# A change to a kernel

A Trainium2 kernel in raw Bass. Each change is traced through the code before it is run; then its result is given, and at the end why.

## The inputs

From the reference program:

~~~python
kernel_name = 'mk_cond_resid_d2_seqx_r2_0ec298'
_drawn_inputs = setup_inputs
def setup_inputs(seed: int=0):
    np.random.seed(seed)
    _w = jnp.asarray
    def _rec_inputs():
        import jax
        import jax.numpy as jnp
        _rk = jax.random.key(seed)
        x = -7.109e-05 + 0.9999 * jax.random.normal(jax.random.fold_in(_rk, 1), (32, 128, 2048), jnp.float32)
        _lenS = 128 - jax.random.randint(jax.random.fold_in(_rk, 7), (32,), 0, max(1, 128 // 4) + 1, jnp.int32)
        _lenS2 = 128 - jax.random.randint(jax.random.fold_in(_rk, 8), (32,), 0, max(1, 128 // 4) + 1, jnp.int32)
        itok_B_0_15 = jax.random.randint(jax.random.fold_in(_rk, 11), (32,), 0, 16, jnp.int32)
        itok_B_0_7 = jax.random.randint(jax.random.fold_in(_rk, 12), (32,), 0, 8, jnp.int32)
        return (x, itok_B_0_15, itok_B_0_7)
    x, itok_B_0_15, itok_B_0_7 = _rec_inputs()
    def _L0_cond_setup():
        import jax, jax.numpy as jnp
        import numpy as np
        B, C, T = (64, 128, 2048)
        S, D = (16, 128)
        key = jax.random.key(seed)
        k1, k2, k3 = jax.random.split(key, 3)
        x = jax.random.normal(k1, (B, C, T), dtype=jnp.float32)
        condition = jax.random.randint(k2, (B,), 0, S, dtype=jnp.int64)
        bound = float(np.sqrt(6.0 / C))
        weights = jax.random.uniform(k3, (S, C, D), dtype=jnp.float32, minval=-bound, maxval=bound)
        return {'x': x, 'condition': condition, 'weights': weights}
    _L0_cond_all = _L0_cond_setup()
    _L0_cond_in = {k: v for k, v in _L0_cond_all.items() if k in ('weights',)}
    del _L0_cond_all
    def _L1_cond_setup():
        import jax, jax.numpy as jnp
        import numpy as np
        TOP_K = 2
        LANG_BIAS = 5.0
        SCALING = 32.0 / 16.0
        LANGUAGE_PAD_ID = -1
        key = jax.random.key(seed)
        ks = jax.random.split(key, 6)
        B, T, D, O, E, R = (4, 1024, 2048, 2048, 8, 16)
        x = jax.random.normal(ks[0], (B, T, D), dtype=jnp.float32)
        language_ids = jax.random.randint(ks[1], (B,), 0, E).astype(jnp.int64)
        W = jax.random.normal(ks[2], (O, D), dtype=jnp.float32) * (1.0 / np.sqrt(D))
        Wr = jax.random.normal(ks[3], (E, D), dtype=jnp.float32) * (1.0 / np.sqrt(D))
        A = jax.random.normal(ks[4], (E, R, D), dtype=jnp.float32) * (1.0 / np.sqrt(D))
        Bm = jax.random.normal(ks[5], (O, R), dtype=jnp.float32) * 0.0
        Bm = jnp.broadcast_to(Bm, (E, O, R)) + jax.random.normal(ks[5], (E, O, R), dtype=jnp.float32) * 0.02
        return {'x': x, 'language_ids': language_ids, 'W': W, 'Wr': Wr, 'A': A, 'B': Bm}
    _L1_cond_all = _L1_cond_setup()
    _L1_cond_in = {k: v for k, v in _L1_cond_all.items() if k in ('W', 'Wr', 'A', 'B')}
    del _L1_cond_all
    return {'x': x, 'itok_B_0_15': itok_B_0_15, 'itok_B_0_7': itok_B_0_7, 'L0_cond_weights': _L0_cond_in['weights'], 'L1_cond_W': _L1_cond_in['W'], 'L1_cond_Wr': _L1_cond_in['Wr'], 'L1_cond_A': _L1_cond_in['A'], 'L1_cond_B': _L1_cond_in['B']}
def setup_inputs(seed=0):
    import zlib
    import numpy as np
    out = dict(_drawn_inputs(seed))
    spreads = {}
    factors = {}
    for name, (base, spread) in spreads.items():
        noise = np.random.default_rng([zlib.crc32(name.encode()), seed]).standard_normal(out[name].shape)
        drawn = base * np.exp(spread * noise) if base else spread * noise
        out[name] = jnp.asarray(drawn.astype(out[name].dtype))
    for name, factor in factors.items():
        out[name] = (out[name] * factor).astype(out[name].dtype)
    return out
~~~

## The kernel

This version passes the check below.

~~~python
from contextlib import ExitStack
import concourse.bass as bass
from concourse import mybir
ALU = mybir.AluOpType
ACT = mybir.ActivationFunctionType
AX = mybir.AxisListType
F32 = mybir.dt.float32
F16 = mybir.dt.float16
I32 = mybir.dt.int32
P = 128
NQ = 512
TOP = 2.0 ** 14
LEAST = 2.0 ** -40
X1_DOWN = 1.0 / (2 * P * TOP)
EXPONENT = 0x7F800000
LANG_BIAS = 5.0
SCALING = 2.0
W_STEPS = 5
X_STEPS = 7
TURN_AT = 10
ROUTE_STEPS = 18
def cond_resid_kernel(nc, x, cond, lang, w0, wT, wrT, aT, bT, out):
    B, C, D = x.shape
    S = w0.shape[0]
    O = wT.shape[1]
    E = wrT.shape[1]
    ER = aT.shape[1]
    R = ER // E
    K = D // P
    NO = O // NQ
    RA = ER + E
    GROUP = NQ // P
    NG = K // GROUP
    HALF = 2
    assert C == P and ER == P and D == O and K == 4 * NO and B % 2 == 0 and B >= 6 and E == 8
    WR, A, BT = NO, NO + 1, NO + 2
    NW = NO + 3
    with ExitStack() as ctx:
        def sb(name, shape, dt):
            return ctx.enter_context(nc.sbuf_tensor(name, shape, dt))
        def sem(name):
            return ctx.enter_context(nc.semaphore(name))
        def bank(name):
            return ctx.enter_context(nc.psum_tensor(name, [P, NQ], F32))
        w_words = sb("w_words", [P, NO, K, NQ], F32)
        w_parts = w_words[:].bitcast(F16).rearrange("p o k (h n) -> p o k h n", h=2)
        ra_parts = sb("ra_parts", [P, K, 2, RA], F16)
        wr_words = sb("wr_words", [P, K, E], F32)
        b_parts = sb("b_parts", [P, NO, 2, NQ], F16)
        x_in = sb("x_in", [P, D], F32)
        wc_in = sb("wc_in", [P, P], F32)
        wc = sb("wc", [P, P], F32)
        x_parts = sb("x_parts", [P, 2, D], F16)
        wc_parts = sb("wc_parts", [P, 2, P], F16)
        spots = sb("spots", [P, 2, HALF, NQ], F32)
        x1_parts = sb("x1_parts", [P, 2, 2, K, P], F16)
        out_sb = sb("out_sb", [P, 2, D], F32)
        ident = sb("ident", [P, P], F32)
        ra = sb("ra", [P, RA], F32)
        chosen = sb("chosen", [P, E, R], F32)
        gated = sb("gated", [P, P], F32)
        gated_parts = sb("gated_parts", [P, 2, P], F16)
        ids = sb("ids", [P, 2, B], I32)
        lang_f = sb("lang_f", [P, B], F32)
        expert_no = sb("expert_no", [P, E], F32)
        tie_key = sb("tie_key", [P, E], F32)
        bias = sb("bias", [P, B, E], F32)
        w_max = sb("w_max", [P, NO, K // GROUP], F32)
        w_top = sb("w_top", [P, NW], F32)
        w_all = sb("w_all", [P, NW], F32)
        w_pow = sb("w_pow", [P, NW], F32)
        w_inv = sb("w_inv", [P, NW], F32)
        w_scale = sb("w_scale", [P, NW], F32)
        w_back = sb("w_back", [P, NW], F32)
        x_top = sb("x_top", [P, 2], F32)
        x_all = sb("x_all", [P, 2], F32)
        x_pow = sb("x_pow", [P, 2], F32)
        x_scale = sb("x_scale", [P, 2], F32)
        x_back = sb("x_back", [P, 2], F32)
        pair_back = sb("pair_back", [P, 2, NW], F32)
        back = sb("back", [P, 2, NW], F32)
        rt = sb("rt", [P, 6, E], F32)
        rs = sb("rs", [P, 8], F32)
        lora_back = sb("lora_back", [P, 2], F32)
        pool_scratch = sb("pool_scratch", [P, 1], F32)
        sums = [bank(f"sums{i}") for i in range(2)]
        lora = [bank(f"lora{i}") for i in range(2)]
        raw = [bank(f"raw{i}") for i in range(2)]
        ps_ra = bank("ps_ra")
        ps_g = bank("ps_g")
        LAST = NO - 1
        w_at = [w_words[:, min(o + 1, LAST)] for o in range(NO)]
        a_words = x1_parts[:, 1].rearrange("p h k n -> p (h k n)").bitcast(F32).rearrange("p (k n) -> p k n", n=ER)
        b_words = out_sb[:, 0, :].rearrange("p (o n) -> p o n", n=NQ)
        pieces = [(a_words, ra_parts[:, :, 0, 0:ER], ra_parts[:, :, 1, 0:ER], A, None),
                  (wr_words[:], ra_parts[:, :, 0, ER:RA], ra_parts[:, :, 1, ER:RA], WR, None)]
        ra_done = len(pieces)
        first_w = []
        early = [NG - 1] + list(range(NG - 1))
        split_order = [list(range(K // HALF)) for _ in range(NO)]
        split_order[LAST - 1] = [g * GROUP // HALF + i for g in early for i in range(GROUP // HALF)]
        for o in range(NO):
            first_w.append(len(pieces))
            for h in split_order[o]:
                ks = slice(h * HALF, (h + 1) * HALF)
                pieces.append((w_at[o][:, ks, :], w_parts[:, o, ks, 0, :], w_parts[:, o, ks, 1, :], o,
                               spots[:, h % 2] if o == LAST else None))
            if o == 0:
                first_b = len(pieces)
                pieces.append((b_words, b_parts[:, :, 0, :], b_parts[:, :, 1, :], BT, None))
                b_done = len(pieces)
        in_place = first_w[LAST]
        per_w = K // HALF
        w_done = [first_w[o] + per_w for o in range(NO)]
        small = [A, WR, BT]
        turn_of = {c: n for n, c in enumerate([A, WR, 0, BT, 1, 2, 3])}
        bounds = [A, (0, 1), WR, (0, 0), (0, 3), BT, (1, 0), (1, 1), (1, 2), (1, 3), (2, 0), (2, 1), (3, 0),
                  (3, 2)]
        bound_at = {what: n + 1 for n, what in enumerate(bounds)}
        def last_bound(o):
            return max(bound_at[what] for what in bounds if what not in small and what[0] == o)
        ids_in = sem("ids_in")
        a_in = sem("a_in")
        wr_in = sem("wr_in")
        b_in = sem("b_in")
        w_in = [[sem(f"w_in{o}_{g}") for g in range(NG)] for o in range(NO)]
        x_loaded = sem("x_loaded")
        stored = [sem(f"stored{u}") for u in range(2)]
        zeroed = sem("zeroed")
        consts_made = sem("consts_made")
        diagonal_in = sem("diagonal_in")
        bias_step = sem("bias_step")
        bound_in = sem("bound_in")
        w_part_max = sem("w_part_max")
        top_found = sem("top_found")
        top_shared = sem("top_shared")
        w_step = sem("w_step")
        scaled_in = sem("scaled_in")
        w_high_in = sem("w_high_in")
        w_low_in = sem("w_low_in")
        x_top_found = sem("x_top_found")
        x_top_shared = sem("x_top_shared")
        x_step = sem("x_step")
        x_high_in = sem("x_high_in")
        x_low_in = sem("x_low_in")
        raw_filled = sem("raw_filled")
        x1_high_in = sem("x1_high_in")
        x1_low_in = sem("x1_low_in")
        back_in = sem("back_in")
        pair_back_in = sem("pair_back_in")
        ra_filled = sem("ra_filled")
        ra_low_out = sem("ra_low_out")
        route_step = sem("route_step")
        exp_in = sem("exp_in")
        gated_in = sem("gated_in")
        gated_turned = sem("gated_turned")
        gated_high_in = sem("gated_high_in")
        gated_low_in = sem("gated_low_in")
        lora_filled = sem("lora_filled")
        lora_drained = sem("lora_drained")
        sums_filled = sem("sums_filled")
        sums_drained = sem("sums_drained")
        block = ctx.enter_context(nc.Block())
        wT_dram = wT.rearrange("(k p) (o n) -> p o k n", p=P, n=NQ)
        x_halves = [slice(0, D // 2), slice(D // 2, D)]
        LOOP = (2, B // 2 - 1)
        def known(b, below):
            return isinstance(b, int) and b < below
        @block.sync
        def _(sp):
            def load_matrix(b):
                which = sp.value_load(ids[0:1, 0, bass.ds(b, 1)], min_val=0, max_val=S - 1)
                sp.dma_start(wc_in[:], w0[bass.ds(which, 1), :, :].rearrange("a c t -> (a c) t")
                             ).then_inc(x_loaded, 16)
            def load(b):
                sp.wait_ge(x_low_in, b * 3)
                sp.dma_start(x_in[:], x[bass.ds(b, 1), :, :].rearrange("a c t -> (a c) t")
                             ).then_inc(x_loaded, 16)
                load_matrix(b)
            def store(b, u, cols, m):
                sp.wait_ge(sums_drained, m)
                sp.dma_start(out[bass.ds(b, 1), :, cols].rearrange("a c t -> (a c) t"),
                             out_sb[:, u, cols]).then_inc(stored[u], 16)
            def load_w(o, gs=range(NG)):
                for n, g in enumerate(gs):
                    ks = slice(g * GROUP, (g + 1) * GROUP)
                    if o == LAST:
                        sp.wait_ge(w_low_in, first_w[o - 1] + (n + 1) * GROUP // HALF)
                    sp.dma_start(w_at[o][:, ks, :], wT_dram[:, o, ks, :]).then_inc(w_in[o][g], 16)
            front, back_cols = slice(0, LAST * NQ), slice(LAST * NQ, O)
            sp.dma_start(x_in[:], x[0]).then_inc(x_loaded, 16)
            sp.dma_start(ids[:, 0, :], cond.rearrange("(a b) -> a b", a=1).to_broadcast([P, B])).then_inc(ids_in, 16)
            sp.dma_start(ids[:, 1, :], lang.rearrange("(a b) -> a b", a=1).to_broadcast([P, B])).then_inc(ids_in, 16)
            sp.dma_start(a_words, aT.rearrange("(k p) n -> p k n", p=P)).then_inc(a_in, 16)
            sp.wait_ge(ids_in, 32)
            load_matrix(0)
            load_w(0, [1])
            sp.dma_start(wr_words[:], wrT.rearrange("(k p) n -> p k n", p=P)).then_inc(wr_in, 16)
            load_w(0, [0, 2, 3])
            load(1)
            sp.dma_start(out_sb[:, 0, :], bT).then_inc(b_in, 16)
            for o in range(1, NO):
                if o == LAST:
                    load(2)
                load_w(o, early if o == LAST else range(NG))
            load(3)
            for u in range(2):
                store(u, u, front, 2 * LAST)
            for u in range(2):
                store(u, u, back_cols, 2 * LAST + u + 1)
            def batch(b, u, loads):
                if loads:
                    load(b + 2)
                store(b, u, front, b * NO + LAST)
                store(b, u, back_cols, b * NO + NO)
            batch(2, 0, True)
            batch(3, 1, True)
            with sp.Fori(*LOOP) as pair:
                for u in range(2):
                    batch(pair * 2 + u, u, True)
            batch(B - 2, 0, False)
            batch(B - 1, 1, False)
            for u in range(2):
                sp.wait_ge(stored[u], 16 * B)
        @block.gpsimd
        def _(pool):
            def share(found, value, all_, top, shared):
                pool.wait_ge(found, value)
                nc.gpsimd.tensor_tensor(pool_scratch[:], expert_no[:, 0:1], expert_no[:, 0:1], ALU.add)
                nc.gpsimd.partition_all_reduce(all_, top, P, bass.bass_isa.ReduceOp.max).then_inc(shared, 1)
            def share_w(c, after=None):
                if after is not None:
                    pool.wait_ge(*after)
                col = slice(c, c + 1)
                found = (bound_in, bound_at[c]) if c in small else (top_found, c + 1)
                share(*found, w_all[:, col], w_top[:, col], top_shared)
            def share_x(b, after=None):
                if after is not None:
                    pool.wait_ge(*after)
                share(x_top_found, b + 1, x_all[:], x_top[:], x_top_shared)
            def add_diagonal(o):
                pool.wait_ge(w_in[o][o], 16)
                for g in range(GROUP):
                    spot = w_at[o][:, o * GROUP + g, g * P:(g + 1) * P]
                    ins = nc.gpsimd.tensor_tensor(spot, spot, ident[:], ALU.add)
                ins.then_inc(diagonal_in, 1)
            nc.gpsimd.memset(ident[:], 0.0).then_inc(zeroed, 1)
            nc.gpsimd.iota(expert_no[:], [[1, E]], base=0, channel_multiplier=0,
                           allow_small_or_imprecise_dtypes=True).then_inc(consts_made, 1)
            pool.wait_ge(zeroed, 1)
            nc.gpsimd.affine_select(out=ident[:], in_=ident[:], compare_op=ALU.not_equal, fill=1.0, base=0,
                                    pattern=[[-1, P]], channel_multiplier=1).then_inc(consts_made, 1)
            pool.wait_ge(consts_made, 2)
            share_w(A)
            share_x(0, (top_shared, 1))
            add_diagonal(0)
            share_w(WR, (x_top_shared, 1))
            share_w(0, (top_shared, 2))
            share_x(1, (top_shared, 3))
            share_w(BT, (x_top_shared, 2))
            add_diagonal(1)
            share_w(1, (top_shared, 4))
            add_diagonal(2)
            share_w(2, (top_shared, 5))
            share_x(2, (top_shared, 6))
            add_diagonal(3)
            share_w(3, (x_top_shared, 3))
            share_x(3, (top_shared, 7))
            for b in (2, 3):
                share_x(b + 2)
            with pool.Fori(*LOOP) as pair:
                for u in range(2):
                    share_x(pair * 2 + (u + 2))
        @block.tensor
        def _(pe):
            def layer0(b, gs=range(NG)):
                for g in gs:
                    if g in (gs[0], NG // 2):
                        pe.wait_ge(x_low_in, b * 3 + (2 + g // (NG // 2)))
                    if not known(b * NG + g, 2):
                        pe.wait_ge(x1_low_in, b * NG + (g - 1))
                    for j in range(GROUP):
                        k = g * GROUP + j
                        for left, right in ((0, 0), (0, 1), (1, 0)):
                            mm = nc.tensor.matmul(raw[g % 2][:, j * P:(j + 1) * P],
                                                  x_parts[:, left, k * P:(k + 1) * P], wc_parts[:, right, :],
                                                  start=(left + right == 0), stop=(left == 1))
                    mm.then_inc(raw_filled, 1)
            def ra_products(b, u):
                for k in range(K):
                    if known(b, 2) and k % GROUP == 0:
                        pe.wait_ge(x1_low_in, b * NG + k // GROUP + 1)
                    nc.tensor.matmul(ps_ra[:, 0:2 * RA], x1_parts[:, u, 0, k, :],
                                     ra_parts[:, k, :, :].rearrange("p h n -> p (h n)"), start=(k == 0), stop=False,
                                     skip_group_check=True)
                    mm = nc.tensor.matmul(ps_ra[:, 0:RA], x1_parts[:, u, 1, k, :], ra_parts[:, k, 0, :],
                                          start=False, stop=(k == K - 1), skip_group_check=True)
                return mm
            def products(bank, n, parts, u, ks=range(K), piece=None):
                for k in ks:
                    if piece is not None and k % HALF == 0:
                        pe.wait_ge(w_low_in, piece[k // HALF])
                    for left, right in ((0, 0), (0, 1), (1, 0)):
                        mm = nc.tensor.matmul(bank[:, 0:n], x1_parts[:, u, left, k, :], parts(k, right),
                                              start=(k == 0 and left + right == 0),
                                              stop=(k == K - 1 and left == 1))
                return mm
            def route(b, u):
                if known(b, 1):
                    pe.wait_ge(w_low_in, ra_done)
                else:
                    pe.wait_ge(route_step, (b - 1) * ROUTE_STEPS + 1)
                if not known(b, 2):
                    pe.wait_ge(x1_low_in, b * NG + NG)
                ra_products(b, u).then_inc(ra_filled, 1)
            def sums_block(u, o, m, between={}):
                piece = None
                if known(m, 2 * NO) and m == 2 * o:
                    piece = [first_w[o] + split_order[o].index(h) + 1 for h in range(per_w)]
                if not known(m, 2):
                    pe.wait_ge(sums_drained, m - 1)
                bank = sums[(m if isinstance(m, int) else o) % 2]
                parts = lambda k, part: w_parts[:, o, k, part, :]
                k = 0
                for at in sorted(between):
                    products(bank, NQ, parts, u, range(k, at), piece)
                    between[at]()
                    k = at
                products(bank, NQ, parts, u, range(k, K), piece).then_inc(sums_filled, 1)
            def turn_gated(b):
                pe.wait_ge(gated_in, b + 1)
                if not known(b, 1):
                    pe.wait_ge(gated_low_in, b)
                nc.tensor.transpose(ps_g[:, 0:P], gated[:], ident[:]).then_inc(gated_turned, 1)
            def lora_product(b, js=range(NO)):
                pe.wait_ge(gated_high_in, b + 1)
                pe.wait_ge(gated_low_in, b + 1)
                if known(b, 1):
                    pe.wait_ge(w_low_in, b_done)
                for j in js:
                    if not known(b * NO + j, 2):
                        pe.wait_ge(lora_drained, b * NO + (j - 1))
                    for left, right in ((0, 0), (0, 1), (1, 0)):
                        mm = nc.tensor.matmul(lora[j % 2][:], gated_parts[:, left, :], b_parts[:, j, right, :],
                                              start=(left + right == 0), stop=(left == 1))
                    mm.then_inc(lora_filled, 1)
            def batch(b, u, ahead):
                route(b, u)
                sums_block(u, 0, b * NO, {TURN_AT: lambda: turn_gated(b)})
                for h in range(2):
                    lora_product(b, range(2 * h, 2 * h + 2))
                    if ahead:
                        layer0(b + 1, range(2 * h, 2 * h + 2))
                for o in range(1, NO):
                    sums_block(u, o, b * NO + o)
            layer0(0)
            route(0, 0)
            sums_block(0, 0, 0, {12: lambda: layer0(1, range(0, 2)), 14: lambda: layer0(1, range(2, 4))})
            route(1, 1)
            sums_block(1, 0, 1, {6: lambda: turn_gated(0), 9: lambda: lora_product(0)})
            turn_gated(1)
            for o in range(1, NO):
                sums_block(0, o, 2 * o, {4: lambda: lora_product(1)} if o == 1 else {})
                if o == LAST:
                    sums_block(1, o, 2 * o + 1, {4: lambda: layer0(2, range(0, 2)), 9: lambda: layer0(2, range(2, 4))})
                else:
                    sums_block(1, o, 2 * o + 1)
            batch(2, 0, True)
            batch(3, 1, True)
            with pe.Fori(*LOOP) as pair:
                for u in range(2):
                    batch(pair * 2 + u, u, True)
            batch(B - 2, 0, True)
            batch(B - 1, 1, False)
        @block.scalar
        def _(act):
            def split_piece(n):
                words, high, low, c, spot = pieces[n]
                scale = w_scale[:, c:c + 1]
                act.wait_ge(w_step, W_STEPS * turn_of[c] + W_STEPS)
                if spot is None:
                    nc.scalar.activation(high, words, ACT.Copy, scale=scale).then_inc(w_high_in, 1)
                    return
                act.wait_ge(w_low_in, n - 1)
                if n == in_place:
                    act.wait_ge(bound_in, len(bounds))
                nc.scalar.activation(spot, words, ACT.Copy, scale=scale).then_inc(scaled_in, 1)
                act.wait_ge(scaled_in, n - in_place + 1)
                nc.scalar.activation(high, spot, ACT.Copy).then_inc(w_high_in, 1)
            def bound(what):
                if what in small:
                    arrived, words = {A: (a_in, a_words), WR: (wr_in, wr_words[:]), BT: (b_in, b_words)}[what]
                    act.wait_ge(arrived, 16)
                    into = w_top[:, what:what + 1]
                else:
                    o, g = what
                    act.wait_ge(w_in[o][g], 16)
                    if o == g:
                        act.wait_ge(diagonal_in, o + 1)
                    words = w_at[o][:, g * GROUP:(g + 1) * GROUP, :]
                    into = w_max[:, o, g:g + 1]
                if bound_at[what] > 1:
                    act.wait_ge(bound_in, bound_at[what] - 1)
                rows, n = words.shape[1:]
                unused = spots[:].rearrange("p a h n -> p (a h n)")[:, 0:rows * n]
                nc.scalar.activation(unused.rearrange("p (k n) -> p k n", n=n), words, ACT.Abs,
                                     accum_out=into).then_inc(bound_in, 1)
            def split_x(b):
                act.wait_ge(x_step, b * X_STEPS + 5)
                if not known(b, 1):
                    act.wait_ge(raw_filled, b * NG)
                for half in x_halves:
                    nc.scalar.activation(x_parts[:, 0, half], x_in[:, half], ACT.Copy, scale=x_scale[:, 0:1]
                                         ).then_inc(x_high_in, 1)
            def split_x1(b, u, gs=range(NG)):
                if known(b, 2):
                    if b == 1:
                        act.wait_ge(w_low_in, ra_done)
                else:
                    act.wait_ge(sums_filled, 2 * LAST + 1 if known(b, 3) else (b - 1) * NO)
                for g in gs:
                    act.wait_ge(raw_filled, b * NG + (g + 1))
                    nc.scalar.activation(x1_parts[:, u, 0, g * GROUP:(g + 1) * GROUP, :].rearrange("p k n -> p (k n)"),
                                         raw[g % 2][:], ACT.Copy, scale=X1_DOWN).then_inc(x1_high_in, 1)
            def copy_ra(b):
                act.wait_ge(ra_filled, b + 1)
                if not known(b, 1):
                    act.wait_ge(route_step, b * ROUTE_STEPS)
                nc.scalar.activation(ra[:], ps_ra[:, RA:2 * RA], ACT.Copy).then_inc(ra_low_out, 1)
            def exponentials(b):
                act.wait_ge(route_step, b * ROUTE_STEPS + 7)
                nc.scalar.activation(rt[:, 3, :], rt[:, 2, :], ACT.Exp).then_inc(exp_in, 1)
            def split_gated(b):
                act.wait_ge(gated_turned, b + 1)
                if known(b, 2) and b == 1:
                    act.wait_ge(lora_filled, NO)
                nc.scalar.activation(gated_parts[:, 0, :], ps_g[:, 0:P], ACT.Copy).then_inc(gated_high_in, 1)
            def copy_lora(b, u, js=range(NO)):
                act.wait_ge(route_step, b * ROUTE_STEPS + ROUTE_STEPS)
                if known(b, 2):
                    act.wait_ge(w_low_in, b_done)
                else:
                    act.wait_ge(stored[u], b * 16 - 16 * u)
                for j in js:
                    act.wait_ge(lora_filled, b * NO + (j + 1))
                    nc.scalar.activation(out_sb[:, u, j * NQ:(j + 1) * NQ], lora[j % 2][:], ACT.Copy,
                                         scale=lora_back[:, u:u + 1]).then_inc(lora_drained, 1)
            def split_pieces(first, count):
                for n in range(first, first + count):
                    split_piece(n)
            def batch(b, u, ahead):
                copy_ra(b)
                exponentials(b)
                split_gated(b)
                if ahead:
                    split_x(b + 1)
                for h in range(2):
                    copy_lora(b, u, range(2 * h, 2 * h + 2))
                    if ahead:
                        split_x1(b + 1, 1 - u, range(2 * h, 2 * h + 2))
            bound(A)
            bound((0, 1))
            split_x(0)
            bound(WR)
            split_pieces(0, 1)
            split_x1(0, 0, range(0, 2))
            bound((0, 0))
            split_x1(0, 0, range(2, 4))
            split_pieces(1, 1)
            bound((0, 3))
            bound(BT)
            split_pieces(first_w[0], 6)
            copy_ra(0)
            split_pieces(first_w[0] + 6, 2)
            split_x(1)
            bound((1, 0))
            bound((1, 1))
            split_x1(1, 1, range(0, 2))
            split_x1(1, 1, range(2, 4))
            bound((1, 2))
            exponentials(0)
            bound((1, 3))
            split_pieces(first_b, 1)
            copy_ra(1)
            split_gated(0)
            split_pieces(first_w[1], 1)
            copy_lora(0, 0, range(0, 2))
            exponentials(1)
            copy_lora(0, 0, range(2, 4))
            split_pieces(first_w[1] + 1, 3)
            split_gated(1)
            split_pieces(first_w[1] + 4, 3)
            copy_lora(1, 1)
            split_pieces(first_w[1] + 7, 1)
            for g in range(2):
                bound((2, g))
            split_pieces(first_w[2], per_w)
            bound((3, 0))
            bound((3, 2))
            split_pieces(first_w[3], per_w)
            split_x(2)
            split_x1(2, 0)
            batch(2, 0, True)
            batch(3, 1, True)
            with act.Fori(*LOOP) as pair:
                for u in range(2):
                    batch(pair * 2 + u, u, True)
            batch(B - 2, 0, True)
            batch(B - 1, 1, False)
        @block.vector
        def _(dve):
            def step(ins, which, value):
                ins.then_inc(which, 1)
                dve.wait_ge(which, value)
            def power_and_inverse(which, s, all_, pow_, inv):
                step(nc.vector.tensor_scalar(all_, all_, LEAST, None, ALU.max), which, s + 1)
                step(nc.vector.tensor_scalar(pow_.bitcast(I32), all_.bitcast(I32), EXPONENT, None,
                                             ALU.bitwise_and), which, s + 2)
                step(nc.vector.reciprocal(inv, pow_), which, s + 3)
            def find_part(o, g):
                dve.wait_ge(w_in[o][g], 16)
                if g == o:
                    dve.wait_ge(diagonal_in, o + 1)
                nc.vector.tensor_reduce(w_max[:, o, g:g + 1], w_at[o][:, g * GROUP:(g + 1) * GROUP, :],
                                        AX.XY, ALU.max, apply_absolute_value=True).then_inc(w_part_max, 1)
            def join_parts(o, found):
                if found:
                    dve.wait_ge(w_part_max, found)
                dve.wait_ge(bound_in, last_bound(o))
                nc.vector.tensor_reduce(w_top[:, o:o + 1], w_max[:, o, :], AX.X, ALU.max).then_inc(top_found, 1)
            def scale_w(c):
                col = slice(c, c + 1)
                s = turn_of[c] * W_STEPS
                dve.wait_ge(top_shared, turn_of[c] + 1)
                power_and_inverse(w_step, s, w_all[:, col], w_pow[:, col], w_inv[:, col])
                nc.vector.tensor_scalar(w_back[:, col], w_pow[:, col], 1.0 / TOP, None, ALU.mult).then_inc(w_step, 1)
                nc.vector.tensor_scalar(w_scale[:, col], w_inv[:, col], TOP, None, ALU.mult).then_inc(w_step, 1)
            def split_pieces(first, count):
                for n in range(first, first + count):
                    words, high, low, c, spot = pieces[n]
                    dve.wait_ge(w_high_in, n + 1)
                    if spot is None:
                        nc.vector.scalar_tensor_tensor(low, words, w_scale[:, c:c + 1], high, ALU.mult, ALU.subtract
                                                       ).then_inc(w_low_in, 1)
                    else:
                        nc.vector.tensor_tensor(low, spot, high, ALU.subtract).then_inc(w_low_in, 1)
            def find_x_top(b):
                dve.wait_ge(x_loaded, b * 32 + 32)
                if not known(b, 1):
                    dve.wait_ge(x_low_in, b * 3)
                s = b * X_STEPS
                nc.vector.tensor_tensor(wc[:], wc_in[:], ident[:], ALU.add).then_inc(x_step, 1)
                nc.vector.tensor_reduce(x_top[:, 0:1], x_in[:], AX.X, ALU.max, apply_absolute_value=True)
                dve.wait_ge(x_step, s + 1)
                nc.vector.tensor_reduce(x_top[:, 1:2], wc[:], AX.X, ALU.max, apply_absolute_value=True
                                        ).then_inc(x_top_found, 1)
            def scale_x(b, u):
                s = b * X_STEPS
                dve.wait_ge(x_top_shared, b + 1)
                power_and_inverse(x_step, s + 1, x_all[:], x_pow[:], x_scale[:])
                step(nc.vector.tensor_scalar(x_scale[:], x_scale[:], TOP, None, ALU.mult), x_step, s + 5)
                powers = x_back[:, u:u + 1]
                nc.vector.tensor_scalar(powers, x_pow[:, 0:1], x_pow[:, 1:2], 1.0 / (TOP * TOP * X1_DOWN),
                                        ALU.mult, ALU.mult).then_inc(x_step, 1)
                if not known(b, 1):
                    dve.wait_ge(raw_filled, b * NG)
                step(nc.vector.tensor_scalar(wc_parts[:, 0, :], wc[:], x_scale[:, 1:2], None, ALU.mult),
                     x_step, s + 7)
                if not known(b, 2):
                    nc.vector.tensor_scalar(back[:, u, :], w_back[:], powers, None, ALU.mult).then_inc(back_in, 1)
                nc.vector.scalar_tensor_tensor(wc_parts[:, 1, :], wc[:], x_scale[:, 1:2], wc_parts[:, 0, :],
                                               ALU.mult, ALU.subtract).then_inc(x_low_in, 1)
            def split_x(b):
                for n, half in enumerate(x_halves):
                    dve.wait_ge(x_high_in, b * 2 + (n + 1))
                    nc.vector.scalar_tensor_tensor(x_parts[:, 1, half], x_in[:, half], x_scale[:, 0:1],
                                                   x_parts[:, 0, half], ALU.mult, ALU.subtract).then_inc(x_low_in, 1)
            def split_x1(b, u, gs=range(NG)):
                for g in gs:
                    dve.wait_ge(x1_high_in, b * NG + (g + 1))
                    high, low = (x1_parts[:, u, h, g * GROUP:(g + 1) * GROUP, :].rearrange("p k n -> p (k n)")
                                 for h in range(2))
                    nc.vector.scalar_tensor_tensor(low, raw[g % 2][:], X1_DOWN, high, ALU.mult, ALU.subtract
                                                   ).then_inc(x1_low_in, 1)
            def gates(b, u):
                dve.wait_ge(ra_filled, b + 1)
                dve.wait_ge(ra_low_out, b + 1)
                if known(b, 2):
                    powers = pair_back
                    dve.wait_ge(pair_back_in, 2)
                else:
                    powers = back
                    dve.wait_ge(back_in, b - 1)
                r = b * ROUTE_STEPS
                lg, best, less, ex, key, best_key = (rt[:, i, :] for i in range(6))
                total, inv_total, factor, weight, row_top, row_pow, row_inv, row_scale = (
                    rs[:, i:i + 1] for i in range(8))
                step(nc.vector.tensor_tensor(ra[:], ps_ra[:, 0:RA], ra[:], ALU.add), route_step, r + 1)
                step(nc.vector.scalar_tensor_tensor(lg, ra[:, ER:RA], powers[:, u, WR:WR + 1],
                                                    bias[:, bass.ds(b, 1), :].rearrange("p a e -> p (a e)"),
                                                    ALU.mult, ALU.add), route_step, r + 2)
                nc.vector.tensor_scalar(factor, powers[:, u, A:A + 1], SCALING / TOP, None, ALU.mult
                                        ).then_inc(route_step, 1)
                step(nc.vector.max(best, lg), route_step, r + 4)
                step(nc.vector.scalar_tensor_tensor(key, lg, best[:, 1:2], tie_key[:], ALU.is_equal, ALU.mult),
                     route_step, r + 5)
                step(nc.vector.scalar_tensor_tensor(key, lg, best[:, 1:2], key, ALU.is_gt, ALU.add),
                     route_step, r + 6)
                nc.vector.tensor_scalar(less, lg, best[:, 0:1], None, ALU.subtract).then_inc(route_step, 1)
                step(nc.vector.max(best_key, key), route_step, r + 8)
                dve.wait_ge(exp_in, b + 1)
                step(nc.vector.scalar_tensor_tensor(key, key, best_key[:, 1:2], ex, ALU.is_ge, ALU.mult,
                                                    accum_out=total), route_step, r + 9)
                step(nc.vector.reciprocal(inv_total, total), route_step, r + 10)
                step(nc.vector.tensor_scalar(weight, inv_total, factor, None, ALU.mult), route_step, r + 11)
                step(nc.vector.tensor_tensor(chosen[:], ra[:, 0:ER].rearrange("p (e r) -> p e r", e=E),
                                             key.rearrange("p (e a) -> p e a", a=1).to_broadcast([P, E, R]),
                                             ALU.mult), route_step, r + 12)
                step(nc.vector.tensor_reduce(row_top, chosen[:], AX.XY, ALU.max, apply_absolute_value=True),
                     route_step, r + 13)
                power_and_inverse(route_step, r + 13, row_top, row_pow, row_inv)
                nc.vector.tensor_scalar(lora_back[:, u:u + 1], row_pow, weight, w_back[:, BT:BT + 1],
                                        ALU.mult, ALU.mult).then_inc(route_step, 1)
                step(nc.vector.tensor_scalar(row_scale, row_inv, TOP, None, ALU.mult), route_step, r + 18)
                if not known(b, 1):
                    dve.wait_ge(gated_turned, b)
                nc.vector.tensor_scalar(gated[:], chosen[:].rearrange("p e r -> p (e r)"), row_scale, None, ALU.mult
                                        ).then_inc(gated_in, 1)
            def split_gated(b):
                dve.wait_ge(gated_high_in, b + 1)
                if not known(b, 1):
                    dve.wait_ge(lora_filled, b * NO)
                nc.vector.tensor_tensor(gated_parts[:, 1, :], ps_g[:, 0:P], gated_parts[:, 0, :], ALU.subtract
                                        ).then_inc(gated_low_in, 1)
            def powers_of_pair(cols):
                for u in range(2):
                    nc.vector.tensor_scalar(pair_back[:, u, cols], w_back[:, cols], x_back[:, u:u + 1], None,
                                            ALU.mult).then_inc(pair_back_in, 1)
            def add_sums(b, u, o, m):
                cols = slice(o * NQ, (o + 1) * NQ)
                powers = back[:, u, o:o + 1]
                if known(b, 2):
                    powers = pair_back[:, u, o:o + 1]
                    dve.wait_ge(pair_back_in, 2 * o + 4)
                dve.wait_ge(sums_filled, m + 1)
                dve.wait_ge(lora_drained, b * NO + (o + 1))
                nc.vector.scalar_tensor_tensor(out_sb[:, u, cols], sums[(m if isinstance(m, int) else o) % 2][:],
                                               powers, out_sb[:, u, cols], ALU.mult, ALU.add
                                               ).then_inc(sums_drained, 1)
            def batch(b, u, ahead, top_ahead):
                gates(b, u)
                if ahead:
                    scale_x(b + 1, 1 - u)
                split_gated(b)
                if ahead:
                    split_x(b + 1)
                add_sums(b, u, 0, b * NO)
                if ahead:
                    split_x1(b + 1, 1 - u)
                for o in range(1, NO):
                    add_sums(b, u, o, b * NO + o)
                if top_ahead:
                    find_x_top(b + 2)
            dve.wait_ge(ids_in, 32)
            dve.wait_ge(consts_made, 2)
            step(nc.vector.tensor_copy(lang_f[:], ids[:, 1, :]), bias_step, 1)
            nc.vector.tensor_scalar(tie_key[:], expert_no[:], -1.0 / 16, 0.5, ALU.mult, ALU.add)
            for e in range(E):
                nc.vector.tensor_scalar(bias[:, :, e], lang_f[:], expert_no[:, e:e + 1], LANG_BIAS,
                                        ALU.is_equal, ALU.mult)
            find_x_top(0)
            scale_w(A)
            scale_x(0, 0)
            split_x(0)
            scale_w(WR)
            split_x1(0, 0, range(0, 2))
            find_part(0, 2)
            split_x1(0, 0, range(2, 4))
            split_pieces(0, 1)
            join_parts(0, 1)
            split_pieces(1, 1)
            scale_w(0)
            split_pieces(first_w[0], 2)
            find_x_top(1)
            split_pieces(first_w[0] + 2, 2)
            scale_x(1, 1)
            split_pieces(first_w[0] + 4, 2)
            split_x(1)
            split_pieces(first_w[0] + 6, 2)
            split_x1(1, 1, range(0, 2))
            scale_w(BT)
            split_x1(1, 1, range(2, 4))
            dve.wait_ge(w_step, 4 * W_STEPS)
            powers_of_pair(slice(WR, A + 1))
            powers_of_pair(slice(0, 1))
            gates(0, 0)
            join_parts(1, 1)
            split_pieces(first_b, 1)
            scale_w(1)
            dve.wait_ge(w_step, 5 * W_STEPS)
            powers_of_pair(slice(1, 2))
            split_gated(0)
            gates(1, 1)
            split_pieces(first_w[1], 1)
            add_sums(0, 0, 0, 0)
            split_pieces(first_w[1] + 1, 3)
            split_gated(1)
            split_pieces(first_w[1] + 4, 3)
            find_part(2, 3)
            split_pieces(first_w[1] + 7, 1)
            add_sums(1, 1, 0, 1)
            find_part(2, 2)
            join_parts(2, 3)
            scale_w(2)
            dve.wait_ge(w_step, 6 * W_STEPS)
            powers_of_pair(slice(2, 3))
            add_sums(0, 0, 1, 2)
            split_pieces(first_w[2], per_w)
            find_x_top(2)
            add_sums(1, 1, 1, 3)
            find_part(3, 1)
            find_part(3, 3)
            join_parts(3, 5)
            scale_w(3)
            dve.wait_ge(w_step, 7 * W_STEPS)
            powers_of_pair(slice(3, 4))
            split_pieces(first_w[3], 1)
            scale_x(2, 0)
            split_pieces(first_w[3] + 1, 1)
            add_sums(0, 0, 2, 4)
            split_pieces(first_w[3] + 2, 4)
            add_sums(1, 1, 2, 5)
            split_pieces(first_w[3] + 6, 2)
            split_x(2)
            add_sums(0, 0, 3, 6)
            split_x1(2, 0)
            find_x_top(3)
            add_sums(1, 1, 3, 7)
            batch(2, 0, True, True)
            batch(3, 1, True, True)
            with dve.Fori(*LOOP) as pair:
                for u in range(2):
                    batch(pair * 2 + u, u, True, True)
            batch(B - 2, 0, True, False)
            batch(B - 1, 1, False, False)
def kernel(x, itok_B_0_15, itok_B_0_7, L0_cond_weights, L1_cond_W, L1_cond_Wr, L1_cond_A, L1_cond_B):
    import numpy as np
    import concourse.bacc as bacc
    from concourse.bass_utils import run_bass_kernel_spmd
    E, R, D = L1_cond_A.shape
    O = L1_cond_W.shape[0]
    arrays = {
        "x": x,
        "cond": itok_B_0_15,
        "lang": itok_B_0_7,
        "w0": L0_cond_weights,
        "wT": np.transpose(L1_cond_W),
        "wrT": np.transpose(L1_cond_Wr),
        "aT": np.transpose(np.reshape(L1_cond_A, (E * R, D))),
        "bT": np.reshape(np.transpose(L1_cond_B, (0, 2, 1)), (E * R, O)),
    }
    arrays = {name: np.ascontiguousarray(a) for name, a in arrays.items()}
    nc = bacc.Bacc("TRN2", target_bir_lowering=False, num_devices=1)
    args = [nc.dram_tensor(name, a.shape, mybir.dt.from_np(a.dtype), kind="ExternalInput").ap()
            for name, a in arrays.items()]
    args.append(nc.dram_tensor("out", x.shape, mybir.dt.float32, kind="ExternalOutput").ap())
    cond_resid_kernel(nc, *args)
    r = run_bass_kernel_spmd(nc, [arrays], core_ids=[0])
    return r.results[0]["out"]
~~~

## The check

Each version is built for the chip and then run in the instruction-level simulator with its race detector on. The run must end, and the outputs must be finite and agree with the reference within bounds. A version can fail by a data race, a semaphore race, a deadlock, NaN or inf, wrong values, a read of memory that it has not written, or a refusal by the build. The simulator fills memory that was never written with NaN and refuses most reads of bytes that still belong to an earlier tile.

## Change 1, to the kernel above

~~~diff
--- before.py
+++ after.py
@@ -114,7 +114,7 @@
         w_done = [first_w[o] + per_w for o in range(NO)]
         small = [A, WR, BT]
         turn_of = {c: n for n, c in enumerate([A, WR, 0, BT, 1, 2, 3])}
-        bounds = [A, (0, 1), WR, (0, 0), (0, 3), BT, (1, 0), (1, 1), (1, 2), (1, 3), (2, 0), (2, 1), (3, 0),
+        bounds = [A, WR, (0, 1), (0, 0), (0, 3), (1, 0), BT, (1, 1), (1, 2), (1, 3), (2, 0), (2, 1), (3, 0),
                   (3, 2)]
         bound_at = {what: n + 1 for n, what in enumerate(bounds)}
         def last_bound(o):
@@ -125,6 +125,7 @@
         b_in = sem("b_in")
         w_in = [[sem(f"w_in{o}_{g}") for g in range(NG)] for o in range(NO)]
         x_loaded = sem("x_loaded")
+        matrix_loaded = sem("matrix_loaded")
         stored = [sem(f"stored{u}") for u in range(2)]
         zeroed = sem("zeroed")
         consts_made = sem("consts_made")
@@ -171,7 +172,7 @@
             def load_matrix(b):
                 which = sp.value_load(ids[0:1, 0, bass.ds(b, 1)], min_val=0, max_val=S - 1)
                 sp.dma_start(wc_in[:], w0[bass.ds(which, 1), :, :].rearrange("a c t -> (a c) t")
-                             ).then_inc(x_loaded, 16)
+                             ).then_inc(matrix_loaded, 16)
             def load(b):
                 sp.wait_ge(x_low_in, b * 3)
                 sp.dma_start(x_in[:], x[bass.ds(b, 1), :, :].rearrange("a c t -> (a c) t")
@@ -251,10 +252,10 @@
             nc.gpsimd.affine_select(out=ident[:], in_=ident[:], compare_op=ALU.not_equal, fill=1.0, base=0,
                                     pattern=[[-1, P]], channel_multiplier=1).then_inc(consts_made, 1)
             pool.wait_ge(consts_made, 2)
-            share_w(A)
-            share_x(0, (top_shared, 1))
+            share_x(0)
+            share_w(A, (x_top_shared, 1))
+            share_w(WR, (top_shared, 1))
             add_diagonal(0)
-            share_w(WR, (x_top_shared, 1))
             share_w(0, (top_shared, 2))
             share_x(1, (top_shared, 3))
             share_w(BT, (x_top_shared, 2))
@@ -459,21 +460,21 @@
                     if ahead:
                         split_x1(b + 1, 1 - u, range(2 * h, 2 * h + 2))
             bound(A)
-            bound((0, 1))
             split_x(0)
             bound(WR)
             split_pieces(0, 1)
             split_x1(0, 0, range(0, 2))
-            bound((0, 0))
+            bound((0, 1))
             split_x1(0, 0, range(2, 4))
             split_pieces(1, 1)
+            bound((0, 0))
             bound((0, 3))
-            bound(BT)
             split_pieces(first_w[0], 6)
             copy_ra(0)
             split_pieces(first_w[0] + 6, 2)
             split_x(1)
             bound((1, 0))
+            bound(BT)
             bound((1, 1))
             split_x1(1, 1, range(0, 2))
             split_x1(1, 1, range(2, 4))
@@ -545,12 +546,13 @@
                     else:
                         nc.vector.tensor_tensor(low, spot, high, ALU.subtract).then_inc(w_low_in, 1)
             def find_x_top(b):
-                dve.wait_ge(x_loaded, b * 32 + 32)
+                dve.wait_ge(x_loaded, b * 16 + 16)
+                nc.vector.tensor_reduce(x_top[:, 0:1], x_in[:], AX.X, ALU.max, apply_absolute_value=True)
+                dve.wait_ge(matrix_loaded, b * 16 + 16)
                 if not known(b, 1):
                     dve.wait_ge(x_low_in, b * 3)
                 s = b * X_STEPS
                 nc.vector.tensor_tensor(wc[:], wc_in[:], ident[:], ALU.add).then_inc(x_step, 1)
-                nc.vector.tensor_reduce(x_top[:, 0:1], x_in[:], AX.X, ALU.max, apply_absolute_value=True)
                 dve.wait_ge(x_step, s + 1)
                 nc.vector.tensor_reduce(x_top[:, 1:2], wc[:], AX.X, ALU.max, apply_absolute_value=True
                                         ).then_inc(x_top_found, 1)
@@ -661,24 +663,24 @@
                     add_sums(b, u, o, b * NO + o)
                 if top_ahead:
                     find_x_top(b + 2)
+            dve.wait_ge(consts_made, 2)
+            find_x_top(0)
             dve.wait_ge(ids_in, 32)
-            dve.wait_ge(consts_made, 2)
             step(nc.vector.tensor_copy(lang_f[:], ids[:, 1, :]), bias_step, 1)
             nc.vector.tensor_scalar(tie_key[:], expert_no[:], -1.0 / 16, 0.5, ALU.mult, ALU.add)
             for e in range(E):
                 nc.vector.tensor_scalar(bias[:, :, e], lang_f[:], expert_no[:, e:e + 1], LANG_BIAS,
                                         ALU.is_equal, ALU.mult)
-            find_x_top(0)
+            scale_x(0, 0)
             scale_w(A)
-            scale_x(0, 0)
             split_x(0)
             scale_w(WR)
             split_x1(0, 0, range(0, 2))
+            split_pieces(0, 1)
+            split_x1(0, 0, range(2, 4))
             find_part(0, 2)
-            split_x1(0, 0, range(2, 4))
-            split_pieces(0, 1)
+            split_pieces(1, 1)
             join_parts(0, 1)
-            split_pieces(1, 1)
             scale_w(0)
             split_pieces(first_w[0], 2)
             find_x_top(1)
~~~

### Trace

1. Hunks, in diff order.
   - `bounds` is reordered: WR becomes 2, (0,1) 3, (1,0) 6 and BT 7. A 1, (0,0) 4, (0,3) 5 and (1,1) onward keep their numbers.
   - A new semaphore `matrix_loaded` takes the increments of `load_matrix`; `x_loaded` keeps only the x loads.
   - Pool now runs share_x(0), share_w(A), share_w(WR), add_diagonal(0).
   - Scalar moves bound((0,1)), bound((0,0)) and bound(BT).
   - `find_x_top` reduces `x_in` into `x_top[:,0:1]` before the matrix wait and the `x_low_in` wait.
   - Vector prologue: find_x_top(0) goes ahead of the ids work, scale_x(0,0) ahead of scale_w(A), and find_part(0,2) and split_pieces(0,1)/(1,1) are shuffled.

2. Does `bounds` match the order in which Scalar issues? Scalar's calls run A, WR, (0,1), (0,0), (0,3), (1,0), BT, (1,1), (1,2), (1,3), (2,0), (2,1), (3,0), (3,2), which is 1 to 14 exactly. Each call waits `bound_in >= bound_at - 1` on a count already issued, so none blocks on itself. All of them write the dump area `spots`, and that chain orders the writes. `last_bound(0)` is 5, `last_bound(1)` is 10, and the in-place pieces still wait for 14.

3. Semaphore split. `x_loaded` rises by 16 per batch and Vector waits `b * 16 + 16`; `matrix_loaded` does the same. Can two DMAs in flight share one of them? The Trainium skill's DMA page warns that a later DMA's partial increments can meet an earlier wait. load(1) waits `x_low_in >= 3`. Batch 0's third increment comes after Vector has passed both waits at 16, so x[0] and matrix 0 have landed. load(b) waits `b * 3` in the same way for b = 2 and for loop trips, so one DMA per semaphore is in flight. No other wait names the old total of 32 on `x_loaded`; `ids_in` 32 is a different semaphore. This is in fact cleaner than one shared count.

4. `find_x_top`'s moved reduce. It reads `x_in` after `x_loaded` for b, so the data is there.
   - Could it overwrite `x_top[:,0:1]` while Pool still reduces batch b-1? scale_x(b-1) waits `x_top_shared >= b` and precedes it: find_x_top(1) follows scale_x(0,0), find_x_top(2) follows scale_x(1,1), find_x_top(3) follows scale_x(2,0), and in a batch `scale_x(b + 1, 1 - u)` stands before `find_x_top(b + 2)`.
   - The `x_low_in` wait still stands before `wc` is written. For x it was already implied, since load(b) waited for it.
   - `x_top_found` is attached to the second reduce, on the same engine; the skill calls Vector's queue strict FIFO and gives a drain after each operation. The tensor_tensor and its `x_step` wait now lie between the two reduces, so the first has finished long before.
   - `x_in` is overwritten only after `x_low_in` of that batch, which Vector increments later than the reduce.

5. find_x_top(0) before `ids_in`. It needs `ident`; `dve.wait_ge(consts_made, 2)` was kept ahead of it. `wc_in` is guarded by `matrix_loaded` 16, and SP waits for `ids_in` itself. `lang_f` and `bias` still follow `ids_in` 32, and gates(0,0) reads `bias` after many self-waits. `x_step` goes to 1 here; scale_x(0,0) then waits for 2, 3, 4, 5, 7. Consistent.

6. Pool's order. share_x(0) waits `x_top_found` 1, which needs only loads and constants. share_w(A) waits `x_top_shared` 1 and `bound_in` 1, from Scalar's first instruction. share_w(WR) waits `top_shared` 1 and `bound_in` 2. The scratch write of each share therefore follows completion of the previous share. share_w(0) waits `top_shared` 2, still the count after WR. The turns A, WR, 0, BT, 1, 2, 3 agree with `turn_of`.

7. Could the opening deadlock? By hand:
   - Scalar bound(A), then split_x(0) waiting `x_step` 5.
   - Vector find_x_top(0), then scale_x(0,0) waiting `x_top_shared` 1: Pool supplies it first. `x_step` reaches 7 and `x_low_in` 1.
   - Vector scale_w(A) waits `top_shared` 1: bound(A) is done. `w_step` 5.
   - Scalar split_x(0), bound(WR); Vector split_x(0) brings `x_low_in` to 3; scale_w(WR) gets `top_shared` 2 from Pool.
   - Scalar piece 0 needs `w_step` 5, then split_x1 groups 0 and 1 need `raw_filled` 1 and 2. PE has `x_low_in` 2.
   - Vector split_x1 groups 0 and 1, then piece 0 low with `w_high_in` 1. PE group 2 needs `x1_low_in` 1, group 3 needs 2: both already given.
   - Scalar bound((0,1)) waits only `w_in[0][1]` and `bound_in` 2; then groups 2, 3 and piece 1 with `w_step` 10.
   - Scalar bound((0,0)) waits `diagonal_in` 1: add_diagonal(0) comes after share_w(WR), already free. bound((0,3)) makes 5.
   - Vector find_part(0,2), piece 1, then join_parts(0,1) with `w_part_max` 1 and `bound_in` 5. `top_found` 1, then share_w(0), `top_shared` 3, scale_w(0).
   No circular wait appears.

8. The BT move is tighter. share_w(BT) waits `bound_in` 7 and add_diagonal(1) stands behind it. Scalar's bound((1,1)) needs `diagonal_in` 2; bound(BT) is issued just before it, so Pool can go on. Reaching bound(BT) needs split_x(1), hence scale_x(1,1), hence share_x(1), which Pool runs before share_w(BT). Vector's split_x1(1,1) waits for Scalar after bound((1,1)), and no earlier Vector step needs BT: scale_w(BT) follows it. `b_in` is loaded after load(1), which needs `x_low_in` 3. It closes.

9. Aliases. `a_words` lies in `x1_parts[:, 1]`; split_x1(1,1) still waits `w_low_in >= ra_done`, and bound(A) precedes piece 0. `b_words` is `out_sb[:,0]`; copy_lora(0) still waits `b_done`, and bound(BT) precedes the first_b piece on Scalar. The pieces are still issued 0, 1, first_w0 on both engines, so `w_high_in` and `w_low_in` keep their meaning. PSUM accesses keep their waits.

10. Forecast: no fault found. The riskiest new access is the early `x_top[:, 0:1]` reduce against Pool's read, closed by `dve.wait_ge(x_top_shared, b + 1)` in the preceding scale_x; next is the BT and diagonal chain, closed by bound(BT) standing before bound((1,1)). The version is expected to pass.

Verdict before the run: it passes the check (chance of passing: 93 in 100).

### Result

The version passed the check.

## Why change 1 passed

A near version failed with a data race:

~~~text
RaceCondition: Single-core race (core 0)
READ(ident) without proper synchronization with prior op WRITE(ident) which is Pool instruction #8, but this READ is only synchronized with Pool instructions through #4.
Prior Instruction I-307 :  PL TensorScalarAffineSelect out=[dt.float32@ident_set:[[128, 128], [1, 128]]] in=[R[Pool_val_1065353216_308], dt.float32@ident_set:[[128, 128], [1, 128]]] base=0 pattern=[[-1, 128]] channel_multiplier=1 compare_op=AluOpType.not_equal fill_value=nan  update:S[consts_made]++1
[cut]
~~~

From that version to this one:

~~~diff
--- before.py
+++ after.py
@@ -115,5 +115,5 @@
         small = [A, WR, BT]
         turn_of = {c: n for n, c in enumerate([A, WR, 0, BT, 1, 2, 3])}
-        bounds = [A, WR, (0, 1), (0, 0), (0, 3), BT, (1, 0), (1, 1), (1, 2), (1, 3), (2, 0), (2, 1), (3, 0),
+        bounds = [A, WR, (0, 1), (0, 0), (0, 3), (1, 0), BT, (1, 1), (1, 2), (1, 3), (2, 0), (2, 1), (3, 0),
                   (3, 2)]
         bound_at = {what: n + 1 for n, what in enumerate(bounds)}
@@ -470,5 +470,4 @@
             bound((0, 0))
             bound((0, 3))
-            bound(BT)
             split_pieces(first_w[0], 6)
             copy_ra(0)
@@ -476,4 +475,5 @@
             split_x(1)
             bound((1, 0))
+            bound(BT)
             bound((1, 1))
             split_x1(1, 1, range(0, 2))
@@ -664,7 +664,7 @@
                 if top_ahead:
                     find_x_top(b + 2)
+            dve.wait_ge(consts_made, 2)
             find_x_top(0)
             dve.wait_ge(ids_in, 32)
-            dve.wait_ge(consts_made, 2)
             step(nc.vector.tensor_copy(lang_f[:], ids[:, 1, :]), bias_step, 1)
             nc.vector.tensor_scalar(tie_key[:], expert_no[:], -1.0 / 16, 0.5, ALU.mult, ALU.add)
~~~

The place most easily broken is the Vector prologue. The change puts `find_x_top(0)` ahead of the ids work, and its `nc.vector.tensor_tensor(wc[:], wc_in[:], ident[:], ALU.add)` reads `ident`, which Pool writes with a memset and then with `affine_select`. `dve.wait_ge(consts_made, 2)` now stands before the call. The iota and the `affine_select` each add 1, so 2 means that both have completed.

In the near version that wait stood after `find_x_top(0)` and after `ids_in`. The call's own waits, `x_loaded` 16 and `matrix_loaded` 16, count DMAs and order nothing against Pool. The message names `ident`, with Pool's `TensorScalarAffineSelect` (I-307, `update:S[consts_made]++1`) as the prior write, and says that the read is synchronized with Pool only through #4 while the write is #8. The reading instruction is cut off; it is likely that `tensor_tensor`. In the passing kernel before the change, the same read followed the same wait.

The rule comes from the code and the message, and a skill page agrees that engines run in parallel and meet only through semaphores: a read of another engine's output needs a wait that shows the producing instruction complete. The BT hunks also differ between the two versions, but they do not touch `ident`.

On a chip. No chip run of this version is shown, and a pass in the simulator leaves that open.

The trace in hindsight. Step 5 decided it: it names the read of `ident` in the moved `find_x_top(0)` and closes it with "`dve.wait_ge(consts_made, 2)` was kept ahead of it". Recounted: 1 from the iota plus 1 from `affine_select` is 2. The `bounds` numbers (14 in all, BT at 7), the `x_step` waits 2, 3, 4, 5, 7 and the `w_step` values 5 and 10 hold as well. No step misjudges the outcome, but step 8 is loose where it says that `scale_w(BT)` follows Vector's `split_x1(1,1)`: it stands between that split's two halves, which does no harm because Scalar issues `bound(BT)` before both. Step 10 ranked the `x_top` reduce and the BT chain as riskiest, while the near run broke on `ident`. The pass settles, for the simulator, the doubts about deadlock in steps 7 and 8 and about `x_top` reuse in step 4.

To carry over. When a call is moved to the front of an engine's program, list each buffer it reads that another engine makes, and check that a wait that shows that buffer's last writer complete still stands before the call; here the call's own waits for DMA arrivals did not cover the constant built on Pool.
